# A change to a kernel

A Trainium2 kernel in raw Bass. Each change is traced through the code before it is run; then its result is given, and at the end why.

## The inputs

From the reference program:

~~~python
kernel_name = 'mk_decoder_preln_d1_seqx_r8_9a05ab'
~~~

The reference program's inputs, by name, type and shape:

~~~text
x: float32 [4, 256, 256]
ctx_512: float32 [4, 256, 64]
L0_attn_Wq: float32 [256, 1024]
L0_attn_Wk: float32 [256, 2048]
L0_attn_Wv: float32 [256, 2048]
L0_attn_Wb: float32 [256, 16]
L0_attn_Wa: float32 [256, 8]
L0_attn_A_log: float32 [8]
L0_attn_dt_bias: float32 [8]
L0_attn_conv_q_w: float32 [1024, 1, 4]
L0_attn_conv_k_w: float32 [2048, 1, 4]
L0_attn_conv_v_w: float32 [2048, 1, 4]
L0_attn_Wg: float32 [256, 1024]
L0_attn_norm_w: float32 [128]
L0_attn_Wo: float32 [1024, 256]
L0_xattn_Wq: float32 [64, 64]
L0_xattn_Wk: float32 [64, 64]
L0_xattn_gamma_raw: float32 []
L0_ffn_gate_w: float32 [8, 256]
L0_ffn_base_gate_up: float32 [256, 1408]
L0_ffn_base_down: float32 [704, 256]
L0_ffn_expert_gate_up: float32 [8, 256, 1408]
L0_ffn_expert_down: float32 [8, 704, 256]
~~~

## The kernel

This version passes the check below. Parts that the changes do not touch are left out, as marked.

~~~python
from contextlib import ExitStack
import numpy as np
import concourse.bass as bass
from concourse import mybir
F32 = mybir.dt.float32
ALU = mybir.AluOpType
ACT = mybir.ActivationFunctionType
P = 128
BATCH, SEQ, HID = 4, 256, 256
T = BATCH * SEQ
KT_H = HID // P
TT_N = T // P
HEADS, DH = 8, 128
STEPS = 64
CH = SEQ // STEPS
MU = 2 * STEPS
BC = BATCH * CH
NB = 32
BLOCKS = MU // NB
# ... lines 20 to 23 left out
TOPK = int(SEQ * 0.3)
ROUNDS = -(-TOPK // 8)
LN_EXP = "natural_log_exp_and_others"
# ... lines 27 to 50 left out
    out["tiles"] = np.broadcast_to(np.arange(SLOT_TILES), (P, SLOT_TILES))
    out["filled"] = np.broadcast_to(P * np.arange(TT_N), (P, TT_N))
    return {k: v.astype(np.float32) for k, v in out.items()}
MASKS = mask_table()
MASK_AT = {}
# ... lines 56 to 60 left out
def some(v):
    return not isinstance(v, int) or v > 0
class Head:
    def __init__(self, h, par, use):
        self.h, self.par, self.use = h, par, use
def run_heads(step):
    head = lambda h: Head(h, h % 2, h // 2) if 0 <= h < HEADS else None
    for s in range(HEADS + 3):
        step(head(s), head(s - 1), head(s - 2), head(s - 3))
def number(A, B, C, E):
# ... lines 71 to 107 stand in the diff
    return out
ORDER = order_table()
AT_ORDER = list(ORDER)
# ... lines 111 to 113 left out
def attention(nc, ctx, t, dram):
    sb, sem = t["sb"], t["sem"]
    masks, gam, gwT = t["masks"], t["gam"], t["gwT"]
    def mask(name, first=0, rows=P):
        at, n = MASK_AT[name]
        return masks[first:first + rows, at:at + n]
    ident, ones = mask("ident"), mask("ones")
    eps, one = (mask("scal")[:, i:i + 1] for i in (3, 4))
# ... lines 122 to 131 left out
    g_sb = sb("g_sb", [P, HEADS, BC // 2])
# ... lines 133 to 140 left out
    sh = [sb(f"sh{i}", [P, 4, BC]) for i in range(2)]
    kT = [sb(f"kT{i}", [P, BATCH, CH, MU]) for i in range(2)]
    qE = [sb(f"qE{i}", [P, BATCH, CH, STEPS]) for i in range(2)]
    vtok = [sb(f"vtok{i}", [P, BATCH, CH, DH]) for i in range(2)]
    mq = [sb(f"mq{i}", [P, BATCH, CH, STEPS]) for i in range(2)]
    gate = [sb(f"gate{i}", [P, T]) for i in range(2)]
    R = sb("R", [P, BATCH, DH])
    U = R
    S = sb("S", [P, BATCH, DH])
# ... lines 150 to 153 left out
    kend = sb("kend", [P, BATCH, CH - 1, DH])
# ... lines 155 to 158 left out
    minus_beta = sb("minus_beta", [P, BC])
# ... lines 160 to 162 left out
    kq = sb("kq", [P, BC, MU + STEPS])
    kraw, qraw = kq[:, :, 0:MU], kq[:, :, MU:MU + STEPS]
    dx = sb("dx", [P, BC, STEPS])
# ... lines 166 to 172 stand in the diff
    P32 = sb("P32", [P, BC, NB])
    XP = sb("XP", [P, BC, STEPS])
    blk = sb("blk", [P, NB, NB])
# ... lines 176 to 181 stand in the diff
    zt = vraw[:, 512:512 + 384].rearrange("p (i n) -> p i n", i=3)
    flat = [w[:, :, :, :].rearrange("p b c n -> p (b c n)") for w in (kT[1], vtok[1], TT[1])]
    hT, kcT = flat[0][0:CTX, 0:T], flat[0][0:CTX, T:2 * T]
    qcT, ctok = flat[1][0:CTX, 0:T], flat[1][:, T:T + 512]
    wqk, wqkT = flat[1][0:CTX, T + 512:T + 640], flat[1][0:CTX, T + 640:T + 768]
# ... lines 187 to 192 stand in the diff
    t["slots_zeroed"] = slots_zeroed
    xn = kq[:, :, :].rearrange("p m c -> p (m c)")[:, 0:2 * T].rearrange("p (n d) -> p n d", n=TT_N)
# ... lines 195 to 222 left out
    g_done = sem("g_done")
# ... lines 224 to 232 left out
    sh_done = sem("sh_done")
    proj_done = sem("proj_done")
    evac_done = sem("evac_done")
# ... lines 236 to 243 stand in the diff
    norm_mm = sem("norm_mm")
    turn_done = sem("turn_done")
# ... lines 246 to 251 left out
    qe_done = sem("qe_done")
    b_mm = sem("b_mm")
    at_done = sem("at_done")
    qk_used = sem("qk_used")
    kend_done = sem("kend_done")
# ... lines 257 to 260 left out
    p64_done = sem("p64_done")
    tt_done = sem("tt_done")
# ... lines 263 to 265 left out
    inv_step = sem("inv_step")
    inv_done = sem("inv_done")
# ... lines 268 to 273 stand in the diff
    u_done = sem("u_done")
    o_mm = sem("o_mm")
    o_done = sem("o_done")
    s_mm = sem("s_mm")
# ... lines 278 to 282 left out
    acc_done = sem("acc_done")
# ... lines 284 to 288 left out
    raised = {"pe": [o_mm, oss_mm, u_mm], "dve": [acc_done, og_step], "act": [osq_done]}
    def raise_once(eng, who):
# ... lines 291 to 297 stand in the diff
            was, wh, wn = AT_ORDER[at]
            pe.wait_ge(left[was], PER_HEAD[was] * wh + wn + 1 + (1 if was == "out" else 0))
    def item_done(eng, kind, h, n):
        eng.wait_ge(b_mm, ORDER[kind, h, n] + 1)
# ... lines 302 to 304 left out
    def sync_program(sp):
# ... lines 306 to 310 left out
        sp.dma_start(rows[:, 0, :], dram["A_log"].rearrange("(a n) -> a n", a=1).to_broadcast([P, HEADS])).then_inc(small_in, 16)
        sp.dma_start(rows[:, 1, :], dram["dt_bias"].rearrange("(a n) -> a n", a=1).to_broadcast([P, HEADS])).then_inc(small_in, 16)
        for i, (w, j) in enumerate((("cq", 0), ("ck", 0), ("ck", 1), ("cv", 0), ("cv", 1))):
            src = dram[w].rearrange("(j h p) a k -> j p h (a k)", p=P, h=HEADS)[j]
# ... lines 315 to 344 left out
        blocks = a_blocks.rearrange("(p x) -> p x", x=NB * NB)
        solved = inverses.rearrange("(p r k i) -> k p r i", k=2, r=HALF, i=NB)
        back = inverses.rearrange("(n q r i) -> q r n i", n=BC, q=BLOCKS, r=NB)
        def gather(B):
            for u in range(2):
                sp.wait_ge(at_done, 8 * B.h + 4 * u + 4)
                for q in range(BLOCKS):
                    rows_ = slice(q * NB, (q + 1) * NB)
                    sp.dma_start(diag[q][:, 8 * u:8 * u + 8, :], aT[rows_, 2 * u:2 * u + 2, :, rows_].rearrange("p b c n -> p (b c) n")).then_inc(a_out, 16)
# ... lines 354 to 374 stand in the diff
                sp.wait_ge(at_done, 8 * HEADS)
                sp.wait_ge(qk_used, 8 * HEADS)
                sp.wait_ge(qe_done, 2 * HEADS)
# ... lines 378 to 381 left out
            if A:
                if A.h >= 2:
                    sp.wait_ge(b_mm, ORDER["gate", A.h - 2, 1] + 1)
                sp.dma_start(wg[A.par][:, :, :], dram["Wg"].rearrange("(k p) (h n) -> h p k n", p=P, n=DH)[A.h]).then_inc(wg_in[A.par], 16)
            if C:
# ... lines 387 to 394 stand in the diff
        run_heads(step)
    PROJ = [1, 2, 0, 3, 4]
    def context_products(pe, first, end):
        mm = nc.tensor.matmul
        if first == 0:
            pe.wait_ge(ctx_in, 48)
        for i in range(first, end):
            bank = bankC[i % 2]
# ... lines 403 to 421 left out
    def context_copies(act, first, end):
        dst = [hT[:, 0:512], hT[:, 512:T], wqkT, qcT[:, 0:512], qcT[:, 512:T], kcT[:, 0:512], kcT[:, 512:T]] \
            + [simout[:, i * 512:(i + 1) * 512] for i in range(4)]
        for i, d in list(enumerate(dst))[first:end]:
            act.wait_ge(ctx_mm, i + 1)
            rows_, cols = d.shape[0], d.shape[1]
            nc.scalar.activation(d, bankC[i % 2][0:rows_, 0:cols], ACT.Copy).then_inc(ctx_used, 1)
    def tensor_program(pe):
        mm = nc.tensor.matmul
# ... lines 431 to 438 left out
        def gate_logits():
            pe.wait_ge(small_in, 16 * 10)
            pe.wait_ge(xnt_done, 4)
            for n in range(BC // 2):
                for kt in range(KT_H):
                    for i, bc in enumerate((n, n + BC // 2)):
                        last = mm(bankN[i * STEPS:(i + 1) * STEPS, n * 24:(n + 1) * 24], xnT[:, kt, bc * STEPS:(bc + 1) * STEPS], wab[:, kt, :],
                                  start=kt == 0, stop=kt == 1)
# ... lines 447 to 454 stand in the diff
                    out = bankC[i][:, k * 64:(k + 1) * 64]
                    if k < 3:
                        last = mm(out, mask(("cum", "rest", "ones")[k], i * STEPS, STEPS), gf[half_, :], start=True, stop=True)
                    else:
                        for j, m in enumerate(("even", "odd")):
                            last = mm(out, mask(m, i * STEPS, STEPS), beta_sb[half_, j, :, :].rearrange("p h n -> p (h n)"),
                                      start=j == 0, stop=j == 1)
            last.then_inc(scal_mm, 1)
        def proj(A, p):
# ... lines 464 to 470 left out
            for kt in range(KT_H):
                last = mm(bankA[p % 2][:, :], wbuf[A.par][:, kt, wblk, :], xnT[:, kt, (p % 2) * 512:(p % 2 + 1) * 512],
                          start=kt == 0, stop=kt == 1)
            last.then_inc(proj_done, 1)
        def gates(B, i, bank):
            if i == 0:
                pe.wait_ge(wg_in[B.par], 16 * (B.use + 1))
# ... lines 478 to 488 stand in the diff
                pe.wait_ge(osums_turned, A.h - 2)
            elif i == 0 and A.h:
                pe.wait_ge(sums_done, 6 * A.h)
            elif i == 0:
                pe.wait_ge(sp_step, 1)
            if i == 4:
                pe.wait_ge(sums_done, 6 * A.h + 4)
            at = i % 4 * P
            for q in range(4):
                last = mm(bankN[32 * q:32 * q + 32, at:at + P], ones[:, 0:32],
                          sq[i % 2].rearrange("p (c t) -> p c t", t=P)[:, :, 32 * q:32 * q + 32], start=True, stop=True)
            last.then_inc(norm_mm, 1)
# ... lines 501 to 509 stand in the diff
            if kind == "out":
                out_proj(X, n, bank).then_inc(b_mm, 1)
                return
            if kind in ("pair", "vtok", "kend"):
                b = n
                if b == 0 and kind != "kend":
                    pe.wait_ge(silu_done, 10 * h + {"pair": 6, "vtok": 10}[kind])
                if kind == "kend":
                    pe.wait_ge(kt_copied, 4 * h + 4)
                for c in range(2 if kind == "pair" else CH):
# ... lines 520 to 524 left out
                    else:
                        at = (b * CH + c) * MU
                        last = nc.tensor.transpose(out, vraw[:, at:at + MU], ident)
                last.then_inc(b_mm, 1)
                return
            if kind == "p32":
# ... lines 531 to 536 stand in the diff
            elif kind == "p64":
                pe.wait_ge(x32_done, 2 * h + n + 1)
            else:
                pe.wait_ge(p64_done, 2 * h + n + 1)
            for k in range(BC // 2):
# ... lines 542 to 544 left out
                if kind == "p32":
                    for g in range(2):
                        src, out = slice(2 * g * NB, (2 * g + 1) * NB), slice((2 * g + 1) * NB, (2 * g + 2) * NB)
                        last = mm(bank[out, k * NB:(k + 1) * NB], a_m[src, out], X1[src, m, :], start=True, stop=True)
                elif kind == "t32":
                    for g in range(2):
                        src, out = slice((2 * g + 1) * NB, (2 * g + 2) * NB), slice(2 * g * NB, (2 * g + 1) * NB)
# ... lines 552 to 618 left out
        def out_proj(E, n, bank):
# ... lines 620 to 622 left out
            for k in range(2):
                tile = 2 * n + k
                last = mm(bank[:, k * HID:(k + 1) * HID], og[:, tile * P:(tile + 1) * P], wo[E.par][:, :], start=True, stop=True)
            return last
# ... lines 627 to 633 stand in the diff
            fill(FIRST)
            if E:
                out_sums(E)
            s = number(A, B, C, E)
# ... lines 638 to 644 stand in the diff
                    context_products(pe, slot, slot + 1)
                if s == HEADS + 1 and 2 <= slot < 2 + TT_N:
                    mix_turn(slot - 2)
                if A and 6 <= slot < 10:
                    norm(A, slot - 6)
                if s == 0 and slot == 0:
                    gate_logits()
                if A and slot < 10:
# ... lines 653 to 659 stand in the diff
        a = nc.scalar.activation
# ... lines 661 to 669 left out
        a(rstd[:, :], lnv[:, :], ACT.Exp, scale=-0.5).then_inc(rstd_done, 1)
        for n in range(4):
            act.wait_ge(xnt_mm, n + 1)
            a(xnT[:, :, 2 * n * P:(2 * n + 2) * P].rearrange("p k (m c) -> p m k c", m=2),
              (bankB + [bankN])[n][:, :].rearrange("p (m k c) -> p m k c", m=2, k=2), ACT.Copy).then_inc(xnt_done, 1)
        n1, n2 = BC // 2 * HEADS, BC // 2 * HEADS * 2
        def gate_values():
            act.wait_ge(z_mm, 1)
            act.wait_ge(small_in, 160)
            a(zs[:, :, :], bankN[:, 0:BC // 2 * 24].rearrange("p (n c) -> p n c", c=24), ACT.Copy).then_inc(sp_step, 1)
            act.wait_ge(sp_step, 3)
            a(zt[:, 1, 0:n1], zt[:, 1, 0:n1], ACT.Exp).then_inc(sp_step, 1)
            act.wait_ge(sp_step, 4)
            a(zt[:, 1, 0:n1], zt[:, 1, 0:n1], ACT.Ln, bias=one).then_inc(sp_step, 1)
# ... lines 684 to 695 stand in the diff
                act.wait_ge(silu_done, 10 * A.h + p - 1)
# ... lines 697 to 699 left out
            a(y[p % 2][:, :, :].rearrange("p b t -> p (b t)"), bankA[p % 2][:, :], ACT.Copy,
              scale=cwh[A.par][:, cb, 3:4]).then_inc(evac_done, 1)
        def silu(A, p):
# ... lines 703 to 713 left out
            src, chunks, j = y[half][:, :, :].rearrange("p b t -> p (b t)"), slice(half * 8, half * 8 + 8), (0, 1, 0, 0, 1)[p // 2]
# ... lines 715 to 720 left out
            if p // 2 <= 2:
                src = src.rearrange("p (m t) -> p m t", t=STEPS)
            a(out, src, ACT.Silu).then_inc(silu_done, 1)
        def gates(B, i, bank):
# ... lines 725 to 740 stand in the diff
            if i == 0 and (not isinstance(A.h, int) or A.h >= 2):
                act.wait_ge(oss_mm, A.h - 1)
            act.wait_ge(silu_done, 10 * A.h + (4 if i < 4 else 6))
            src = kraw[:, 4 * i:4 * i + 4, :] if i < 4 else qraw[:, (i - 4) * 8:(i - 3) * 8, :]
            a(sq[i % 2].rearrange("p (m c) -> p m c", m=4 if i < 4 else 8), src, ACT.Square).then_inc(sq_done, 1)
# ... lines 746 to 750 left out
        def sigmoids():
            act.wait_ge(simb_in, 16)
            act.wait_ge(at_done, 8 * HEADS)
# ... lines 754 to 757 left out
            a(t["am"], t["simb"], ACT.Sigmoid, scale=1.0 / 16).then_inc(sig_done, 1)
            act.wait_ge(gam_done, 3)
            act.wait_ge(sig_done, 1)
            a(t["am"], t["am"], ACT.Copy, scale=gam[:, 2:3]).then_inc(sig_done, 1)
        def keep_k(B):
            for b in range(BATCH):
                if b == 0:
                    act.wait_ge(silu_done, 10 * B.h + 4)
                if b == 0 and (not isinstance(B.h, int) or B.h >= 2):
                    act.wait_ge(ks_mm, 3 * (B.h - 1))
# ... lines 768 to 779 stand in the diff
                return
            if kind == "vtok":
# ... lines 782 to 804 left out
            else:
                a(tt[0:64, ms, 64:128], full[0:64, :, :], ACT.Copy).then_inc(tt_done, 1)
        def scan(C, slot):
            c, ph = slot // 3, slot % 3
            if ph == 2:
                act.wait_ge(o_mm, 4 * C.h + c + 2)
# ... lines 811 to 815 left out
                a(oT[:, :, c * STEPS:(c + 1) * STEPS], bankC[1][:, 0:BATCH * STEPS].rearrange("p (b t) -> p b t", b=BATCH),
                  ACT.Copy).then_inc(o_done, 1)
# ... lines 818 to 839 stand in the diff
                    sigmoids()
                if A and 2 <= slot:
                    silu(A, slot - 2)
                if A and 5 <= slot <= 10:
# ... lines 844 to 852 stand in the diff
        raise_once(dve, "dve")
# ... lines 854 to 861 left out
        for n in range(TT_N):
            v.tensor_scalar(xn[:, n, :], acc[:, n, :], mv[:, n, 0:1], rstd[:, n:n + 1], ALU.subtract, ALU.mult).then_inc(xn_done, 1)
# ... lines 864 to 886 left out
        def conv(A, p, taps):
            cb = PROJ[p // 2]
            src = bankA[p % 2][:, :].rearrange("p (b t) -> p b t", b=2)
# ... lines 890 to 896 left out
        def topk(n, first, end):
            w = simw[n % 2][:, :]
            for k in range(first, end):
                if k == 0:
                    dve.wait_ge(sim_in[n % 2], 16 * (n // 2 + 1))
                if some(2 * ROUNDS * n + k):
                    dve.wait_ge(topk_step, 2 * ROUNDS * n + k)
                if k == 2 * ROUNDS - 1:
                    at = (TOPK - 1) % 8
                    ins = v.tensor_copy(thr[:, n:n + 1], m8[:, at:at + 1])
                elif k % 2 == 0:
                    ins = v.max(out=m8[:, :], in_=w)
                else:
                    ins = v.match_replace(out=w, in_to_replace=m8[:, :], in_values=w, imm_value=-3.0e38)
                ins.then_inc(topk_step, 1)
        def norm_sum(A, i):
# ... lines 913 to 925 left out
            else:
# ... lines 927 to 933 stand in the diff
            v.reciprocal(beta_n[:, :], ksum[:, :]).then_inc(beta_step, 1)
            dve.wait_ge(beta_step, 3 * A.h + 1)
            v.scalar_tensor_tensor(out=minus_beta[:, :], in0=beta_n[:, :], scalar=-1.0, in1=scal[:, :, 3, :][:, A.h, :], op0=ALU.mult,
                                   op1=ALU.mult).then_inc(beta_step, 1)
# ... lines 938 to 972 stand in the diff
            for g in range(2):
                rows_ = slice(2 * g * NB, (2 * g + 1) * NB)
                v.transpose(X1[rows_, :, :], tt[rows_, :, rows_]).then_inc(x1_done, 1)
        def scan(C, slot):
            c, ph = slot // 3, slot % 3
            h, par = C.h, C.par
            if ph == 0 and c > 0:
                if some(3 * h + c):
                    dve.wait_ge(ks_mm, 3 * h + c)
                for b in range(BATCH):
                    v.scalar_tensor_tensor(out=R[:, b, :], in0=bankC[0][:, b * P:(b + 1) * P],
                                           scalar=sh[par][:, 0, b * CH + c:b * CH + c + 1], in1=vtok[par][:, b, c, :],
                                           op0=ALU.mult, op1=ALU.add).then_inc(r_done, 1)
# ... lines 986 to 1019 left out
        def out_rms(E):
# ... lines 1021 to 1024 left out
            v.scalar_tensor_tensor(out=factor[:, :], in0=turned[:, 0:2 * P].rearrange("p (n r) -> p n r", r=32)[:, :, 0], scalar=1.0 / DH, in1=qn[:, E.h, :],
                                   op0=ALU.mult, op1=ALU.add).then_inc(osums_done, 1)
        def out_add(E, n, bank):
            if n == 0:
                dve.wait_ge(factor_done, E.h + 1)
            for k in range(2):
                tile = 2 * n + k
                last = v.scalar_tensor_tensor(out=acc[:, tile, :], in0=bank[:, k * HID:(k + 1) * HID],
                                              scalar=factor[:, tile:tile + 1], in1=acc[:, tile, :], op0=ALU.mult, op1=ALU.add)
            last.then_inc(acc_done, 1)
# ... lines 1035 to 1041 stand in the diff
            fill(FIRST)
            if E:
                out_rms(E)
            s, tiles = number(A, B, C, E), tiles_of(number(A, B, C, E))
            for slot in range(12):
# ... lines 1047 to 1053 left out
                    scan(C, slot)
                if A and 1 <= slot <= 10:
# ... lines 1056 to 1062 stand in the diff
                    gamma_parts()
                    topk(tiles[1], 0, 2 * ROUNDS)
# ... lines 1065 to 1070 left out
                if A and slot == 10:
                    norm_sum(A, 0)
# ... lines 1073 to 1079 stand in the diff
                out_gate(C)
        run_heads(step)
    def gpsimd_program(pool):
# ... lines 1083 to 1086 left out
        def start(A):
            h = A.h
            if not isinstance(h, int) or h >= 2:
                if some(30 * (h - 1)):
# ... lines 1091 to 1103 stand in the diff
                pool.wait_ge(vtok_done, 4 * A.h)
            g.tensor_tensor(kn[:, :], ksum[:, :], half.to_broadcast([P, BC]), ALU.pow).then_inc(kn_done, 1)
# ... lines 1106 to 1124 stand in the diff
                pool.wait_ge(r_done, 12 * (h - 1))
                pool.wait_ge(u_done, 4 * (h - 1))
                pool.wait_ge(s_done, 12 * (h - 1))
            g.tensor_copy(sh[A.par][:, 0:3, :].rearrange("p a k -> p (a k)"),
                          scal[:, :, 0:3, :].rearrange("p h a k -> p h (a k)")[:, h, :])
            g.tensor_copy(sh[A.par][:, 3, :], beta_n[:, :]).then_inc(sh_done, 1)
        def q_decay(A):
# ... lines 1132 to 1138 stand in the diff
                g.tensor_tensor(qE[A.par][:, 2 * i:2 * i + 2, :, :].rearrange("p b c t -> p (b c) t"), qraw[:, i * 8:(i + 1) * 8, :],
                                ex[:, i * 8:(i + 1) * 8, :], ALU.mult).then_inc(qe_done, 1)
        def clear(B):
            if B.h == 1:
                pool.wait_ge(sim_out, 64)
            elif B.h >= 2:
                pool.wait_ge(u_mm, 4 * (B.h - 1) + 1)
            stale = TT[B.par][:, :, :, 3 * NB:].rearrange("p b c n -> p (b c) n")
            g.memset(stale if B.h >= 2 else TT[B.par][:, :, :, :].rearrange("p b c n -> p (b c n)"), 0.0).then_inc(tt_zero, 1)
        def unit(B):
            n = 3 + 2 * (NB - 1) - 1
            if B.h:
                pool.wait_ge(inv_out, 32 * B.h)
            g.memset(inv[:, :, :], 0.0).then_inc(inv_step, 1)
            pool.wait_ge(inv_step, n * B.h + 1)
            for k in range(2):
                half_ = inv[k * STEPS:(k + 1) * STEPS, :, :]
                g.affine_select(out=half_, in_=half_, pattern=[[-2, HALF], [1, NB]], compare_op=ALU.not_equal, fill=1.0, base=-k,
                                channel_multiplier=0).then_inc(inv_step, 1)
            pool.wait_ge(inv_step, n * B.h + 3)
        def invert(B):
            n = 3 + 2 * (NB - 1) - 1
            pool.wait_ge(blk_in, 32 * (B.h + 1))
            for j in range(NB - 1):
# ... lines 1163 to 1165 left out
                g.tensor_tensor(step_term, inv[:, 0:r, j:j + 1].to_broadcast([P, r, k]), blk[:, j:j + 1, j + 1:].to_broadcast([P, r, k]),
                                ALU.mult).then_inc(inv_step, 1)
# ... lines 1168 to 1178 stand in the diff
                invert(B)
            if A:
                if A.h == 0:
# ... lines 1182 to 1192 stand in the diff
FFH = FF // 2
FT = -(-FF // P)
# ... lines 1195 to 1198 left out
def feed_forward(nc, t, dram):
    sb, sem, acc, thr = t["sb"], t["sem"], t["acc"], t["thr"]
# ... lines 1201 to 1204 left out
    at, _ = MASK_AT["ident"]
    ident = masks[:, at:at + P]
    at, _ = MASK_AT["scal"]
# ... lines 1208 to 1210 left out
    tile_no, filled = (masks[:, MASK_AT[n][0]:MASK_AT[n][0] + MASK_AT[n][1]] for n in ("tiles", "filled"))
# ... lines 1212 to 1226 left out
    slot = sb("f_slot", [P, 2, TT_N], mybir.dt.uint32)
# ... lines 1228 to 1232 left out
    back = [sb(f"f_back{i}", [P, HID]) for i in range(4)]
# ... lines 1234 to 1236 left out
    aT = sb("f_actT", [P, 2, FT, P])
# ... lines 1238 to 1313 left out
        for par in range(2):
# ... lines 1315 to 1329 left out
    def tensor_program(pe):
        mm = nc.tensor.matmul
# ... lines 1332 to 1350 left out
        def gate_up(job, xt, e, part):
            for c in (2 * part, 2 * part + 1):
                at = (c % 2) * FF + (c // 2) * FFH
# ... lines 1354 to 1367 left out
        def turn_job(job, par, e, products, turn=None):
# ... lines 1369 to 1398 left out
        first = base(0, 0)
# ... lines 1400 to 1456 left out
        def copy_t(job, par, turn=None):
# ... lines 1458 to 1468 left out
        def turn_job(job, par, turn=None):
# ... lines 1470 to 1659 left out
        t["sem"] = lambda name: ctx.enter_context(nc.semaphore(name))
# ... lines 1661 to 1668 left out
            t["sb"] = lambda name, shape, dt=F32: first.enter_context(nc.sbuf_tensor(name, shape, dt))
            one = attention(nc, first, t, dram)
        t["sb"] = keep
        two = feed_forward(nc, t, dram)
# ... lines 1673 to 1699 left out
def kernel(**inputs):
# ... lines 1701 to 1706 left out
    for short, name in NAMES.items():
# ... lines 1708 to 1711 left out
        dram[short] = nc.dram_tensor(f"in_{short}", a.shape, _mybir.dt.from_np(a.dtype), kind="ExternalInput").ap()
    table = _np.concatenate([MASKS[k] for k in MASKS], axis=1)
    arrays["in_masks"] = table
    dram["masks"] = nc.dram_tensor("in_masks", table.shape, F32, kind="ExternalInput").ap()
    dram["sim"] = nc.dram_tensor("similarities", (TT_N, P, SEQ), F32, kind="Internal").ap()
    dram["slots_x"] = nc.dram_tensor("slots_x", (SLOT_TILES, P, HID), F32, kind="Internal").ap()
    dram["slots_y"] = nc.dram_tensor("slots_y", (JOBS, P, HID), F32, kind="Internal").ap()
    dram["out"] = nc.dram_tensor("out_0", (BATCH, SEQ, HID), F32, kind="ExternalOutput").ap()
# ... lines 1720 to 1722 left out
~~~

## The check

Each version is built for the chip and then run in the instruction-level simulator with its race detector on. The run must end, and the outputs must be finite and agree with the reference within bounds. A version can fail by a data race, a semaphore race, a deadlock, NaN or inf, wrong values, a read of memory that it has not written, or a refusal by the build. The simulator fills memory that was never written with NaN and refuses most reads of bytes that still belong to an earlier tile.

## Change 1, to the kernel above

~~~diff
--- before.py
+++ after.py
@@ -71,37 +71,35 @@
     return A.h if A else B.h + 1 if B else C.h + 2 if C else E.h + 3
 def four(kind):
     return [(kind, b) for b in range(BATCH)]
-FIRST, LAST = "first", "last"
+FIRST, BLOCKS_64, LAST = "first", "blocks of 64", "last"
 FILL = {FIRST: {"B": [("pair", n) for n in range(BC // 2)]},
-        0: {"A": [("dx", 0), ("dx", 1), ("ex", 0), ("ex", 1)]},
         1: {"E": [("out", 0)], "B": [("vtok", 0)]},
         2: {"B": [("vtok", 1)]},
         3: {"B": [("vtok", 2)]},
-        4: {"E": [("out", 1)]},
+        4: {"E": [("out", 1)], "B": [("gate", 0)]},
         5: {"B": [("vtok", 3)]},
         6: {"B": [("kend", 0)]},
         7: {"E": [("out", 2)]},
         8: {"B": [("kend", 1)]},
-        9: {"B": [("gate", 0)]},
+        9: {"B": [("kend", 2), ("gate", 1)]},
         10: {"B": [("p32", 0), ("p32", 1)], "E": [("out", 3)]},
-        11: {"B": [("t32", 0), ("t32", 1), ("kend", 2)]},
-        LAST: {"B": [("x32", 0), ("x32", 1), ("gate", 1), ("p64", 0), ("p64", 1), ("t64", 0), ("t64", 1)]}}
-PLACES = [FIRST] + list(range(12)) + [LAST]
+        11: {"B": [("t32", 0), ("t32", 1)]},
+        BLOCKS_64: {"B": [("x32", 0), ("x32", 1)]},
+        LAST: {"B": [("p64", 0), ("p64", 1), ("t64", 0), ("t64", 1)]}}
+PLACES = [FIRST] + list(range(12)) + [BLOCKS_64, LAST]
 LAG = {"A": 0, "B": 1, "C": 2, "E": 3}
 B_BANKS = 3
-FIRST_DECAYS = 3
-def items_at(place, step):
-    table = FILL[place]
-    if step == 0:
-        table = FILL[0] if place == FIRST_DECAYS else {} if place == 0 else table
-    return table.items()
+SCALARS_AT = 3
+EXP_AT = {0: 7, 1: 2}
+def items_at(place):
+    return FILL.get(place, {}).items()
 def tiles_of(step):
     return [] if step < 2 else [step - 2] if step < HEADS else [HEADS - 2, HEADS - 1] if step == HEADS else []
 def order_table():
     out = {}
     for step in range(HEADS + 3):
         for place in PLACES:
-            for stage, items in items_at(place, step):
+            for stage, items in items_at(place):
                 if 0 <= step - LAG[stage] < HEADS:
                     for kind, n in items:
                         out[kind, step - LAG[stage], n] = len(out)
@@ -166,7 +164,8 @@
     ex = sb("ex", [P, BC, STEPS])
     dm = sb("dm", [P, BC, STEPS])
     y = [sb(f"y{i}", [P, 2, SEQ]) for i in range(2)]
-    gm = sb("gm", [P, BC // 2, STEPS])
+    g_sums = sb("g_sums", [P, 4, HEADS, BC])
+    g_cols, g_rows = g_sums[:, 0, :, :], g_sums[:, 1, :, :].rearrange("p h n -> p (h n)")
     aT = sb("aT", [P, BATCH, CH, MU])
     TT = [sb(f"TT{i}", [P, BATCH, CH, MU]) for i in range(2)]
     X1 = sb("X1", [P, BC, NB])
@@ -176,6 +175,7 @@
     inv = sb("inv", [P, HALF, NB])
     term = sb("term", [P, 136])
     a_blocks = nc.dram_tensor("a_blocks", (BC * BLOCKS * NB * NB,), F32, kind="Internal").ap()
+    sums = nc.dram_tensor("sums", (HEADS * BC * STEPS,), F32, kind="Internal").ap()
     inverses = nc.dram_tensor("inverses", (BC * BLOCKS * NB * NB,), F32, kind="Internal").ap()
     bankA, bankB, bankN, bankC = t["banks"][0:2], t["banks"][2:5], t["banks"][5], t["banks"][6:8]
     zs = vraw[:, 0:BC // 2 * 24].rearrange("p (n c) -> p n c", c=24)
@@ -187,6 +187,7 @@
     simout = flat[2]
     simw = [sb(f"simw{i}", [P, SEQ]) for i in range(2)]
     m8 = sb("m8", [P, 8])
+    dr = sb("dr", [P, BC, STEPS])
     thr = t["thr"]
     zero = oT[:, 0, :]
     zero_done, slots_zeroed = sem("zero_done"), sem("slots_zeroed")
@@ -236,8 +237,14 @@
     conv_step = sem("conv_step")
     silu_done = sem("silu_done")
     gate_done = sem("gate_done")
-    gm_done = sem("gm_done")
-    dx_done = sem("dx_done")
+    rows_mm = sem("rows_mm")
+    rows_done = sem("rows_done")
+    rows_out = sem("rows_out")
+    cols_done = sem("cols_done")
+    dr_in = sem("dr_in")
+    ex_in = sem("ex_in")
+    dr_step = sem("dr_step")
+    fold_done = sem("fold_done")
     ex_done = sem("ex_done")
     dm_done = sem("dm_done")
     sq_done = sem("sq_done")
@@ -268,6 +275,7 @@
     inv_out = sem("inv_out")
     x1_done = sem("x1_done")
     tt_in = sem("tt_in")
+    tt_odd = sem("tt_odd")
     ks_mm = sem("ks_mm")
     r_done = sem("r_done")
     u_mm = sem("u_mm")
@@ -291,7 +299,7 @@
         for n in raised[who]:
             eng.sem_inc(n, 1)
     left = {"pair": qk_used, "kend": kend_done, "vtok": vtok_done, "p32": p32_done, "t32": t32_done, "x32": x32_done,
-            "p64": p64_done, "t64": tt_done, "dx": dx_done, "ex": ex_done, "out": acc_done, "gate": gate_done}
+            "p64": p64_done, "t64": tt_done, "out": acc_done, "gate": gate_done}
     def bank_free(pe, kind, h, n):
         at = ORDER[kind, h, n] - B_BANKS
         if at >= 0:
@@ -354,21 +362,38 @@
             sp.wait_ge(a_out, 32 * BLOCKS * (B.h + 1))
             for k in range(2):
                 sp.dma_start(blk[k * STEPS:(k + 1) * STEPS, :, :].rearrange("p r i -> p (r i)"), blocks).then_inc(blk_in, 16)
+        halves = sums.rearrange("(i p t) -> i p t", i=2, t=STEPS)
+        def rows_to(A_h, out, done):
+            for i in range(2):
+                src = halves[i][A_h * BC // 2:(A_h + 1) * BC // 2, :].rearrange("(a n) t -> a (n t)", a=1)
+                sp.dma_start(out[:, i * BC // 2:(i + 1) * BC // 2, :].rearrange("p n t -> p (n t)"),
+                             src.to_broadcast([P, BC // 2 * STEPS])).then_inc(done, 16)
+        def difference_rows(h):
+            if h:
+                sp.wait_ge(dm_done, h)
+            rows_to(h, dr, dr_in)
+        def decay_rows(h):
+            if h:
+                sp.wait_ge(qe_done, 2 * h)
+            rows_to(h, ex, ex_in)
         def scatter(B):
             sp.wait_ge(inv_done, B.h + 1)
             for k in range(2):
                 sp.dma_start(solved[k], inv[k * STEPS:(k + 1) * STEPS, :, :]).then_inc(inv_out, 16)
             sp.wait_ge(inv_out, 32 * (B.h + 1))
             sp.wait_ge(tt_zero, B.h + 1)
-            for q in range(BLOCKS):
+            for q in (0, 2, 1, 3):
                 rows_ = slice(q * NB, (q + 1) * NB)
-                sp.dma_start(TT[B.par][rows_, :, :, rows_].rearrange("p b c n -> p (b c) n"), back[q]).then_inc(tt_in, 16)
+                sp.dma_start(TT[B.par][rows_, :, :, rows_].rearrange("p b c n -> p (b c) n"),
+                             back[q]).then_inc(tt_odd if q % 2 else tt_in, 16)
         def step(A, B, C, E):
+            s = number(A, B, C, E)
             if B:
                 gather(B)
+            if s == 1:
+                decay_rows(1)
             if A and A.h < HEADS - 1:
                 loads(A.h + 1)
-            s = number(A, B, C, E)
             if 2 <= s <= HEADS:
                 tile_in(s - 1)
             if s == HEADS:
@@ -387,8 +412,19 @@
                 if C.h >= 2:
                     sp.wait_ge(b_mm, ORDER["out", C.h - 2, 3] + 1)
                 sp.dma_start(wo[C.par][:, :], dram["Wo"].rearrange("(h p) n -> h p n", p=P)[C.h]).then_inc(wo_in[C.par], 16)
+            if s == 0:
+                sp.wait_ge(rows_done, 1)
+                for i in range(2):
+                    sp.dma_start(halves[i], g_rows[0:HEADS * BC // 2, i * STEPS:(i + 1) * STEPS]).then_inc(rows_out, 16)
+                sp.wait_ge(rows_out, 32)
+                difference_rows(0)
+                decay_rows(0)
+            if A and A.h < HEADS - 1:
+                difference_rows(A.h + 1)
             if B:
                 scatter(B)
+            if A and 1 <= A.h < HEADS - 1:
+                decay_rows(A.h + 1)
             if s == 1:
                 tiles_out()
                 tile_in(0)
@@ -447,8 +483,13 @@
             last.then_inc(z_mm, 1)
         def scalar_products():
             pe.wait_ge(g_done, 1)
+            gf = g_sb[:, :, :].rearrange("p h n -> p (h n)")
+            for i in range(2):
+                half_ = slice(i * STEPS, (i + 1) * STEPS)
+                last = mm(bankC[0][0:HEADS * BC // 2, 256 + i * STEPS:256 + (i + 1) * STEPS], gf[half_, :],
+                          mask("upto", i * STEPS, STEPS), start=True, stop=True)
+            last.then_inc(rows_mm, 1)
             pe.wait_ge(beta_done, 1)
-            gf = g_sb[:, :, :].rearrange("p h n -> p (h n)")
             for k in range(4):
                 for i in range(2):
                     half_ = slice(i * STEPS, (i + 1) * STEPS)
@@ -478,11 +519,6 @@
             for kt in range(KT_H):
                 last = mm(bank[:, :], wg[B.par][:, kt, :], xnT[:, kt, i * 512:(i + 1) * 512], start=kt == 0, stop=kt == 1)
             return last
-        def decays(A, kind, i, bank):
-            pe.wait_ge(gm_done, A.h + 1)
-            half_ = slice(i * STEPS, (i + 1) * STEPS)
-            return mm(bank[:, :], mask("rest" if kind == "dx" else "ones", i * STEPS, STEPS),
-                      gm[half_, :, :].rearrange("p n t -> p (n t)"), start=True, stop=True)
         def norm(A, i):
             pe.wait_ge(sq_done, 6 * A.h + i + 1)
             if i == 0 and A.h >= 3:
@@ -501,9 +537,6 @@
         def item(kind, n, X):
             h, par, bank = X.h, X.par, bankB[bank_of(kind, X.h, n)]
             bank_free(pe, kind, h, n)
-            if kind in ("dx", "ex"):
-                decays(X, kind, n, bank).then_inc(b_mm, 1)
-                return
             if kind == "gate":
                 gates(X, n, bank).then_inc(b_mm, 1)
                 return
@@ -531,6 +564,8 @@
                 pe.wait_ge(at_done, 8 * h + 4 * n + 4)
                 pe.wait_ge(x1_done, 2 * h + 2)
             elif kind == "t32":
+                if n == 0:
+                    pe.wait_ge(tt_odd, 8 * BLOCKS * (h + 1))
                 pe.wait_ge(p32_done, 2 * h + n + 1)
             elif kind == "x32":
                 pe.wait_ge(t32_done, 2 * h + n + 1)
@@ -627,7 +662,7 @@
         def step(A, B, C, E):
             stages = {"A": A, "B": B, "C": C, "E": E}
             def fill(place):
-                for stage, items in items_at(place, number(A, B, C, E)):
+                for stage, items in items_at(place):
                     if stages[stage]:
                         for kind, n in items:
                             item(kind, n, stages[stage])
@@ -638,7 +673,7 @@
             for slot in range(12):
                 if C:
                     scan(C, slot)
-                if s == 0 and slot == FIRST_DECAYS:
+                if s == 0 and slot == SCALARS_AT:
                     scalar_products()
                 fill(slot)
                 if s == 1 and slot < 11:
@@ -653,7 +688,9 @@
                     proj(A, slot)
                 if A and slot == 11:
                     norm(A, 4)
-                    norm(A, 5)
+            fill(BLOCKS_64)
+            if A:
+                norm(A, 5)
             fill(LAST)
         run_heads(step)
     def scalar_program(act):
@@ -684,12 +721,15 @@
             a(eA[:, :], rows[:, 0, :], ACT.Exp).then_inc(sp_step, 1)
             a(zt[:, 2, 0:n2].rearrange("p (n c) -> p n c", c=16), zs[:, :, 0:16], ACT.Exp, scale=-1.0).then_inc(sp_step, 1)
         def scalar_values():
+            act.wait_ge(rows_mm, 1)
+            a(g_rows[0:HEADS * BC // 2, :], bankC[0][0:HEADS * BC // 2, 256:256 + 2 * STEPS], ACT.Copy).then_inc(rows_done, 1)
             act.wait_ge(scal_mm, 1)
             for i in range(2):
                 v = bankC[i][:, 0:256].rearrange("p (i h n) -> p i h n", i=4, h=HEADS)
                 ns = slice(i * BC // 2, (i + 1) * BC // 2)
                 a(scal[:, :, 0:3, ns].rearrange("p h i n -> p i h n"), v[:, 0:3, :, :], ACT.Exp).then_inc(scal_done, 1)
                 a(scal[:, :, 3, ns], v[:, 3, :, :], ACT.Copy).then_inc(scal_done, 1)
+                a(g_cols[:, :, ns], v[:, 0, :, :], ACT.Copy).then_inc(cols_done, 1)
         def evac(A, p):
             act.wait_ge(proj_done, K_PROJ * A.h + p + 1)
             if some(10 * A.h + p - 1):
@@ -725,16 +765,15 @@
             if B.h >= 2:
                 act.wait_ge(og_step, B.h)
             a(gate[B.par][:, i * 512:(i + 1) * 512], bank[:, :], ACT.Silu).then_inc(gate_done, 1)
-        def decays(A, kind, i, bank):
-            if kind == "dx" and i == 0:
-                nc.scalar.preload_act_table_set(LN_EXP)
-                if A.h:
-                    act.wait_ge(at_done, 8 * A.h)
-                    act.wait_ge(dm_done, 2 * A.h)
-            if kind == "ex" and i == 0 and A.h:
-                act.wait_ge(qe_done, 2 * A.h)
-            a((dx if kind == "dx" else ex)[:, i * 8:(i + 1) * 8, :].rearrange("p n t -> p (n t)"), bank[:, :],
-              ACT.Exp).then_inc(dx_done if kind == "dx" else ex_done, 1)
+        def decays(A):
+            nc.scalar.preload_act_table_set(LN_EXP)
+            act.wait_ge(ex_in, 32 * (A.h + 1))
+            a(ex[:, :, :], ex[:, :, :], ACT.Exp).then_inc(ex_done, 1)
+        def pair_decays(A):
+            act.wait_ge(dr_step, 2 * A.h + 2)
+            if A.h:
+                act.wait_ge(qk_used, 8 * A.h)
+            a(dm[:, :, :], dr[:, :, :], ACT.Exp).then_inc(dm_done, 1)
         def square(A, i):
             if i >= 2:
                 act.wait_ge(norm_mm, 6 * A.h + i - 1)
@@ -768,12 +807,19 @@
                     item_done(act, "kend", B.h - 2, 2)
                 a(kT[B.par][:, b, :, :], kraw[:, b * CH:(b + 1) * CH, :], ACT.Copy).then_inc(kt_copied, 1)
         def item(kind, n, B):
-            if kind not in ("vtok", "p32", "t32", "x32", "p64", "t64", "dx", "ex", "gate"):
+            if kind not in ("vtok", "p32", "t32", "x32", "p64", "t64", "kend", "gate"):
                 return
             item_done(act, kind, B.h, n)
             bank = bankB[bank_of(kind, B.h, n)]
-            if kind in ("dx", "ex"):
-                decays(B, kind, n, bank)
+            if kind == "kend":
+                if n == 0:
+                    act.wait_ge(sh_done, B.h + 1)
+                if B.h:
+                    act.wait_ge(s_mm, 3 * (B.h - 1) + n + 1)
+                for b in range(BATCH):
+                    at = b * CH + n
+                    last = a(kend[:, b, n, :], bank[:, b * P:(b + 1) * P], ACT.Copy, scale=sh[B.par][:, 1, at:at + 1])
+                last.then_inc(kend_done, 1)
                 return
             if kind == "gate":
                 gates(B, n, bank)
@@ -818,22 +864,29 @@
         def step(A, B, C, E):
             stages = {"A": A, "B": B, "C": C, "E": E}
             def fill(place):
-                for stage, items in items_at(place, number(A, B, C, E)):
+                for stage, items in items_at(place):
                     if stages[stage]:
                         for kind, n in items:
                             item(kind, n, stages[stage])
+            s = number(A, B, C, E)
             fill(FIRST)
+            if A and s not in EXP_AT:
+                decays(A)
             if B:
                 keep_k(B)
-            s = number(A, B, C, E)
             for slot in range(12):
+                if A and s not in EXP_AT and slot == 0:
+                    pair_decays(A)
                 if C:
                     scan(C, slot)
                 if s == 0 and slot == 0:
                     gate_values()
                 fill(slot)
-                if s == 0 and slot == FIRST_DECAYS:
+                if s == 0 and slot == SCALARS_AT:
                     scalar_values()
+                if slot == EXP_AT.get(s, -1):
+                    decays(A)
+                    pair_decays(A)
                 if s == 1 and slot < 11:
                     context_copies(act, slot, slot + 1)
                 if s == HEADS and slot == 7:
@@ -844,9 +897,10 @@
                     square(A, slot - 5)
                 if A and slot < 10:
                     evac(A, slot)
-            fill(LAST)
+            fill(BLOCKS_64)
             if C:
                 out_square(C, A.h if A else HEADS - 1)
+            fill(LAST)
         run_heads(step)
     def vector_program(dve):
         v = nc.vector
@@ -927,7 +981,7 @@
                 v.tensor_scalar(qn[:, A.h, :], got, 1e-24, DH * EPS, ALU.max, ALU.mult).then_inc(sums_done, 2)
         def fold_beta(A):
             if some(A.h):
-                dve.wait_ge(dm_done, 2 * A.h)
+                dve.wait_ge(fold_done, A.h)
                 dve.wait_ge(sh_done, A.h)
             dve.wait_ge(sums_done, 6 * A.h + 4)
             dve.wait_ge(scal_done, 5)
@@ -938,35 +992,25 @@
             dve.wait_ge(beta_step, 3 * A.h + 2)
             v.tensor_tensor(beta_n[:, :], beta_n[:, :], scal[:, :, 3, :][:, A.h, :], ALU.mult).then_inc(beta_step, 1)
         def item(kind, n, B):
-            b = n
-            if kind not in ("pair", "kend", "out"):
+            if kind not in ("pair", "out"):
                 return
             item_done(dve, kind, B.h, n)
             bank = bankB[bank_of(kind, B.h, n)][:, :]
             if kind == "out":
                 out_add(B, n, bank)
                 return
-            if kind == "pair":
-                b, cs = n // 2, slice(n % 2 * 2, n % 2 * 2 + 2)
-                both = bank[:, 0:2 * (MU + STEPS)].rearrange("p (c x) -> p c x", c=2)
-                if n == 0:
-                    dve.wait_ge(dm_done, 2 * B.h + 2)
-                v.tensor_tensor(aT[:, b, cs, :].rearrange("p c (t j) -> p c t j", j=2), both[:, :, 0:MU].rearrange("p c (t j) -> p c t j", j=2),
-                                dx[:, 2 * n:2 * n + 2, :].rearrange("p c (n a) -> p c n a", a=1).to_broadcast([P, 2, STEPS, 2]),
-                                ALU.mult).then_inc(at_done, 1)
-                if n == 0 and B.h >= 2:
-                    dve.wait_ge(o_mm, 4 * (B.h - 1) + 1)
-                v.tensor_tensor(mq[B.par][:, b, cs, :], both[:, :, MU:MU + STEPS], dm[:, 2 * n:2 * n + 2, :], ALU.mult).then_inc(qk_used, 1)
-            else:
-                if n == 0:
-                    dve.wait_ge(sh_done, B.h + 1)
-                if B.h:
-                    dve.wait_ge(s_mm, 3 * (B.h - 1) + n + 1)
-                v.tensor_tensor(kend[:, :, n, :], bank.rearrange("p (b n) -> p b n", b=BATCH),
-                                sh[B.par][:, 1, :].rearrange("p (b c a) -> p b c a", b=BATCH, a=1)[:, :, n, :].to_broadcast([P, BATCH, DH]),
-                                ALU.mult).then_inc(kend_done, 1)
+            b, cs = n // 2, slice(n % 2 * 2, n % 2 * 2 + 2)
+            both = bank[:, 0:2 * (MU + STEPS)].rearrange("p (c x) -> p c x", c=2)
+            if n == 0:
+                dve.wait_ge(fold_done, B.h + 1)
+            v.tensor_tensor(aT[:, b, cs, :].rearrange("p c (t j) -> p c t j", j=2), both[:, :, 0:MU].rearrange("p c (t j) -> p c t j", j=2),
+                            dx[:, 2 * n:2 * n + 2, :].rearrange("p c (n a) -> p c n a", a=1).to_broadcast([P, 2, STEPS, 2]),
+                            ALU.mult).then_inc(at_done, 1)
+            if n == 0 and B.h >= 2:
+                dve.wait_ge(o_mm, 4 * (B.h - 1) + 1)
+            v.tensor_tensor(mq[B.par][:, b, cs, :], both[:, :, MU:MU + STEPS], dm[:, 2 * n:2 * n + 2, :], ALU.mult).then_inc(qk_used, 1)
         def turn_blocks(B):
-            dve.wait_ge(tt_in, 16 * BLOCKS * (B.h + 1))
+            dve.wait_ge(tt_in, 8 * BLOCKS * (B.h + 1))
             if B.h:
                 item_done(dve, "p32", B.h - 1, 1)
             tt = TT[B.par][:, :, :, :].rearrange("p b c n -> p (b c) n")
@@ -1035,7 +1079,7 @@
         def step(A, B, C, E):
             stages = {"A": A, "B": B, "C": C, "E": E}
             def fill(place):
-                for stage, items in items_at(place, number(A, B, C, E)):
+                for stage, items in items_at(place):
                     if stages[stage]:
                         for kind, n in items:
                             item(kind, n, stages[stage])
@@ -1056,7 +1100,9 @@
                     conv(A, slot - 1, (2, 3))
                 fill(slot)
                 if tiles and slot == 0:
-                    topk(tiles[0], 0, 8)
+                    topk(tiles[0], 0, 5 if A else 8)
+                if A and tiles and slot == 2:
+                    topk(tiles[0], 5, 9)
                 if not A and tiles and slot == 5:
                     topk(tiles[0], 8, 2 * ROUNDS)
                 if not A and tiles and slot == 9:
@@ -1073,7 +1119,7 @@
                     fold_beta(A)
                 if A and slot == 11:
                     if tiles:
-                        topk(tiles[0], 8, 2 * ROUNDS)
+                        topk(tiles[0], 9, 2 * ROUNDS)
                     norm_sum(A, 1)
             fill(LAST)
             if C:
@@ -1091,13 +1137,6 @@
                     pool.wait_ge(conv_step, 30 * (h - 1))
             g.tensor_copy(cwh[A.par][:, :, :].rearrange("p a k -> p (a k)"),
                           cw[:, :, :, :].rearrange("p h a k -> p h (a k)")[:, h, :]).then_inc(cwh_done, 1)
-            if some(4 * h):
-                item_done(pool, "ex", h - 1, 1)
-            if h == 0:
-                pool.wait_ge(g_done, 1)
-            g.tensor_tensor(gm[:, :, :], g_sb[:, h, :].rearrange("p (n a) -> p n a", a=1).to_broadcast([P, BC // 2, STEPS]),
-                            mask("upto").rearrange("p (a n) -> p a n", a=1).to_broadcast([P, BC // 2, STEPS]),
-                            ALU.mult).then_inc(gm_done, 1)
         def norm(A):
             pool.wait_ge(sums_done, 6 * A.h + 4)
             if some(4 * A.h):
@@ -1106,19 +1145,23 @@
         def out_rms(E):
             pool.wait_ge(osums_done, E.h + 1)
             g.tensor_tensor(factor[:, :], factor[:, :], minus_half.to_broadcast([P, TT_N]), ALU.pow).then_inc(factor_done, 1)
-        def decays(A):
-            h = A.h
-            pool.wait_ge(dx_done, 2 * h + 2)
-            if some(4 * h):
-                pool.wait_ge(qk_used, 8 * h)
-            g.tensor_tensor(dm[:, :, :], dx[:, :, :], mask("seen").rearrange("p (a n) -> p a n", a=1).to_broadcast([P, BC, STEPS]),
-                            ALU.mult).then_inc(dm_done, 1)
+        def differences(h):
+            pool.wait_ge(dr_in, 32 * (h + 1))
+            if h == 0:
+                pool.wait_ge(cols_done, 2)
+            g.tensor_tensor(dr[:, :, :], dr[:, :, :], g_cols[:, h, :].rearrange("p (n a) -> p n a", a=1).to_broadcast([P, BC, STEPS]),
+                            ALU.subtract).then_inc(dr_step, 1)
+            pool.wait_ge(dr_step, 2 * h + 1)
+            g.affine_select(out=dr[:, :, :], in_=dr[:, :, :], pattern=[[0, BC], [2, STEPS]], compare_op=ALU.is_ge, fill=-1000.0, base=1,
+                            channel_multiplier=-1).then_inc(dr_step, 1)
         def fold_beta(A):
             h = A.h
-            pool.wait_ge(dm_done, 2 * h + 1)
+            pool.wait_ge(dm_done, h + 1)
             pool.wait_ge(beta_step, 3 * h + 3)
-            g.tensor_tensor(dx[:, :, :], dx[:, :, :], minus_beta[:, :].rearrange("p (n a) -> p n a", a=1).to_broadcast([P, BC, STEPS]),
-                            ALU.mult).then_inc(dm_done, 1)
+            if h:
+                pool.wait_ge(at_done, 8 * h)
+            g.tensor_tensor(dx[:, :, :], dm[:, :, :], minus_beta[:, :].rearrange("p (n a) -> p n a", a=1).to_broadcast([P, BC, STEPS]),
+                            ALU.mult).then_inc(fold_done, 1)
         def scalars(A):
             h = A.h
             if not isinstance(h, int) or h >= 2:
@@ -1132,7 +1175,7 @@
             for i in range(2):
                 pool.wait_ge(silu_done, 10 * A.h + 5 + i)
                 if i == 0:
-                    pool.wait_ge(ex_done, 2 * A.h + 2)
+                    pool.wait_ge(ex_done, A.h + 1)
                     if not isinstance(A.h, int) or A.h >= 2:
                         if some(4 * (A.h - 1)):
                             pool.wait_ge(o_mm, 4 * (A.h - 1) + 1)
@@ -1168,11 +1211,15 @@
                 pool.wait_ge(inv_step, n * B.h + 2 * j + 4)
                 g.tensor_tensor(inv[:, 0:r, j + 1:], inv[:, 0:r, j + 1:], step_term, ALU.add).then_inc(inv_done if j == NB - 2 else inv_step, 1)
         def step(A, B, C, E):
-            if B:
+            if B and B.h:
                 clear(B)
                 unit(B)
             if A:
                 start(A)
+            if A and A.h == 0:
+                clear(A)
+                unit(A)
+                differences(0)
             if E:
                 out_rms(E)
             if B:
@@ -1182,11 +1229,12 @@
                     pool.wait_ge(scal_done, 4)
                     g.tensor_scalar(scal[:, :, 0, :], scal[:, :, 0, :], -1.0, None, ALU.mult).then_inc(scal_done, 1)
                     pool.wait_ge(scal_done, 5)
-                decays(A)
                 fold_beta(A)
                 norm(A)
                 scalars(A)
                 q_decay(A)
+                if A.h < HEADS - 1:
+                    differences(A.h + 1)
         run_heads(step)
     return {"sync": sync_program, "pe": tensor_program, "act": scalar_program, "dve": vector_program, "pool": gpsimd_program}
 FF = 704
~~~

### Trace

1. The hunks, in order.
- Order table: the "dx" and "ex" items go. "gate" 0 moves to slot 4; "kend" 2 and "gate" 1 move to slot 9. New place `BLOCKS_64` holds "x32". `EXP_AT = {0: 7, 1: 2}`.
- SBUF: `gm` is replaced by `g_sums` [128, 4, 8, 16], viewed as `g_cols` and `g_rows`. New `dr` [128, 16, 64]. New DRAM `sums`.
- Semaphores: `gm_done` and `dx_done` go, nine are added; `left` loses two kinds.
- Sync: `rows_to`, `difference_rows`, `decay_rows`; the scatter is split over `tt_in` and `tt_odd`; `g_rows` is stored to `sums`.
- Tensor: two matmuls into `bankC[0]` columns 256:384; `decays` removed; "t32" waits on `tt_odd`; `fill(BLOCKS_64)` precedes `norm(A, 5)`.
- Scalar: copies into `g_rows` and `g_cols`; new `decays`, `pair_decays`; takes over "kend"; `out_square` moves ahead of `fill(LAST)`.
- Vector: waits on `fold_done`; `tt_in` halved; `topk` ranges split.
- GpSimd: `gm` removed; `differences`; `fold_beta` reads `dm`; `clear` and `unit` of head 0 move to step 0.

2. Space and shapes. `gm` held 2048 bytes per partition and `g_sums` holds 4·8·16·4 = 2048. `dr` adds 4096. The total cannot be formed, since allocations are left out. `sums` has 8192 elements, `halves[i]` is [64, 64]. The matmul takes `gf[half_, :]` [64, 64] as stationary and writes partitions 0:64, row index h·8+n, so `A_h * BC // 2` picks rows 8h:8h+8, 512 contiguous elements, broadcast. The width of "upto" was 64 in `gm`. The shapes agree.

3. Does the bank `bankC[0]` collide in step 0? Tensor program:
`last = mm(bankC[0][0:HEADS * BC // 2, 256 + i * STEPS:256 + (i + 1) * STEPS], gf[half_, :], ...)`, then `last.then_inc(rows_mm, 1)`, then `pe.wait_ge(beta_done, 1)`, then eight groups into `out = bankC[i][:, k * 64:(k + 1) * 64]`, and `last.then_inc(scal_mm, 1)`.
Scalar program: `act.wait_ge(rows_mm, 1)`, then `a(g_rows[...], bankC[0][0:HEADS * BC // 2, 256:256 + 2 * STEPS], ACT.Copy).then_inc(rows_done, 1)`, and only then `act.wait_ge(scal_mm, 1)`.
The copy reads bank 6, partitions 0:64, columns 256:384. The groups with i = 0, k = 0..3 write bank 6, partitions 0:128, columns 0:256. Quadrants 0 and 1 are shared. The copy is released by `rows_mm`. The matmuls are released by `beta_done` alone. The whole of `scalar_products` is printed, and it holds no wait on `rows_done`; the only such wait is on the sync queue.

4. Could `beta_done` order the pair indirectly? Its producer is in lines left out. If it is raised without depending on the copy, the copy and the writes overlap. A direct wait on the copy would be a wait on `rows_done`, a new name whose every use stands in the diff. In the passing version `scalar_values` began with `act.wait_ge(scal_mm, 1)`, so `beta_done` was raised before anything in `scalar_values`; the diff does not move it. Nothing orders the read against the writes. The Trainium skill, "PSUM — Partial Sum Buffer", states that two engines on one bank and quadrant collide even at disjoint columns, and that guards go by bank and quadrant, not by address. This is an unordered bank conflict, met at step 0, slot 3.

5. The two new matmuls themselves: i = 0 takes operands from partitions 0:64, i = 1 from 64:128, and both write bank 6, partitions 0:64, back to back without a wait. The same page says two TensorE writes from different row tiles of one tiling mode into one bank and quadrant also raise the collision. The existing loop sends half i to `bankC[i]`, separate banks; the new loop does not. This second conflict comes just before the one in step 4. The `start=True` of the second clears bits only, and both are single matmuls, so accumulation is unharmed.

6. The `dr` chain. `difference_rows(0)` follows `sp.wait_ge(rows_out, 32)` and raises `dr_in` to 32. `differences(0)` waits for 32 and `cols_done` 2, and raises `dr_step` to 1, then 2. `pair_decays` head 0 waits `dr_step` 2 and raises `dm_done` to 1. `difference_rows(1)` waits `dm_done` 1, `dr_in` reaches 64. Head 3: `dr_in` 128, `dr_step` 7 then 8, wait 2·3+2 = 8. Head 7: 256, 16, 16. The overwrite of `dm` is held by `act.wait_ge(qk_used, 8 * A.h)`; Pool's read of `dm` precedes `fold_done`, which the pair items of that head wait on, so `qk_used` covers it. The counts close.

7. The `ex` chain. `decay_rows(0)` gives `ex_in` 32; `decays` head 0 at slot 7 raises `ex_done` 1; `q_decay` waits `A.h + 1`. `decay_rows(1)` in step 1 waits `qe_done` 2 and gives 64; heads 2..7 are issued in steps 1..6 behind `qe_done` 4..14. Each refill waits for the readers, which wait for the in-place Exp. No shared count can be met early.

8. `dx`. `fold_beta` on Pool waits `dm_done` h+1, `beta_step` 3h+3 and `at_done` 8h, and raises `fold_done` once per head. Vector waits `fold_done` B.h+1 before the pairs and A.h before rewriting `minus_beta`. The mask on `dx` is new: `affine_select` keeps 2t+1−p ≥ 0 and fills −1000, whose Exp is 0. Whether this equals "seen" depends on the mask table, left out.

9. Scatter. q = 0, 2 give `tt_in` 32 per head, and 8·4·(h+1) = 32(h+1); `turn_blocks` reads rows 0:32 and 64:96, blocks 0 and 2. q = 1, 3 give `tt_odd` 32, waited at "t32" n = 0. Both match.

10. Deadlock in step 0? Pool now runs `clear(A)`, `unit(A)`, `differences(0)`, which needs `cols_done` from the scalar slot 3 and `dr_in` from sync. Sync waits `rows_done` after `loads(1)` and the `wg` load. `start(A)` stands first, so `cwh_done` is raised. `g_done` and `beta_done` have producers left out. The scalar slot 7 waits `dr_step` 2, available after slot 3. `inv_step` counts are unchanged: `unit` head 0 reaches 3, and `invert` follows in step 1. No cycle shows in the printed lines.

11. "kend" on the scalar engine keeps both waits. In slot 9 "kend" 2 waits `s_mm` 3(h−1)+3; the matmul behind it is in the tensor `scan`, left out, which precedes `fill(slot)` in each slot. The four copies write disjoint `kend[:, b, n, :]` and raise `kend_done` once, three per head as before. A PSUM source with an SBUF pointer `scale` is legal. "x32" at `BLOCKS_64` is filled on tensor and scalar; vector ignores that kind, so its missing `fill` costs nothing.

12. `topk`: TOPK 76, ROUNDS 10, 20 steps. With A: 0:5, 5:9, 9:20. Without A, step 8: 0:8, 8:20. The ranges are contiguous, so `topk_step` is met throughout.

13. Weighing. The SBUF and DRAM chains close by their counts. Two conflicts on bank 6 remain, both in step 0, slot 3: the pair of row-tile writes, and the scalar read of columns 256:384 against the tensor writes of columns 0:256 with no semaphore between them. The lack of order holds on every schedule. The space growth of 4 KiB and the mask equivalence rest on unseen lines and are only possibilities. The forecast is a data race, a PSUM bank conflict on `bankC[0]`.

Verdict before the run: it fails with a data race (chance of passing: 27 in 100).

### Result

The version failed with a data race.

~~~text
PsumBankConflict: PSUM bank conflict (core 0): PE WRITE(bank6) and the earlier PE WRITE(bank6) both use PSUM bank 6, partitions 0-31, and nothing orders them: the earlier instruction is PE instruction #55 and engine PE is only synchronized with PE instructions through #50. PSUM collision: two Tensor Engine matmuls from different row tiles (stationary operands at SBUF partitions 0 and 64, tiling mode 64x64) write the same PSUM bank quadrant (partitions 0-63 and 0-63) without ordering. The PE array runs different row tiles of one tiling mode concurrently; on trn2 this is NRT error 1004 (PSUM_COLLISION) at 4 or more fp32 columns per matmul and silently wrong sums at 1-2 columns.
Prior Instruction I-628 :  PE Matmult wait:S[g_done]>=1 out=[dt.float32@bank6_set+256:[[512, 64], [1, 64]]] in=[dt.float32@masks_set+896:[[1072, 64], [1, 64]], dt.float32@g_sb_set:[[64, 64], [1, 64]]] start_tensor_calc=True stop_tensor_calc=True tile_size=(64, 64) tile_position=(0, 0) 
Current Instruction I-629 :  PE Matmult out=[dt.float32@bank6_set+320:[[512, 64], [1, 64]]] in=[dt.float32@masks_set+69504:[[1072, 64], [1, 64]], dt.float32@g_sb_set+4096:[[64, 64], [1, 64]]] start_tensor_calc=True stop_tensor_calc=True tile_size=(64, 64) tile_position=(64, 0)  update:S[rows_mm]++1
~~~

## Trying a fix

Step 5 found this: I-628 and I-629, row tiles 0 and 64, both write bank6. A repair can give each half its own `bankC[i]`, as the `k` loop does. Step 3's unordered scalar read is the same slip, so the tensor queue can also wait on `rows_done`.

~~~diff
--- before.py
+++ after.py
@@ -414,5 +414,5 @@
                 sp.dma_start(wo[C.par][:, :], dram["Wo"].rearrange("(h p) n -> h p n", p=P)[C.h]).then_inc(wo_in[C.par], 16)
             if s == 0:
-                sp.wait_ge(rows_done, 1)
+                sp.wait_ge(rows_done, 2)
                 for i in range(2):
                     sp.dma_start(halves[i], g_rows[0:HEADS * BC // 2, i * STEPS:(i + 1) * STEPS]).then_inc(rows_out, 16)
@@ -487,7 +487,8 @@
             for i in range(2):
                 half_ = slice(i * STEPS, (i + 1) * STEPS)
-                last = mm(bankC[0][0:HEADS * BC // 2, 256 + i * STEPS:256 + (i + 1) * STEPS], gf[half_, :],
+                last = mm(bankC[i][0:HEADS * BC // 2, 256:256 + STEPS], gf[half_, :],
                           mask("upto", i * STEPS, STEPS), start=True, stop=True)
             last.then_inc(rows_mm, 1)
+            pe.wait_ge(rows_done, 2)
             pe.wait_ge(beta_done, 1)
             for k in range(4):
@@ -723,5 +724,7 @@
         def scalar_values():
             act.wait_ge(rows_mm, 1)
-            a(g_rows[0:HEADS * BC // 2, :], bankC[0][0:HEADS * BC // 2, 256:256 + 2 * STEPS], ACT.Copy).then_inc(rows_done, 1)
+            for i in range(2):
+                a(g_rows[0:HEADS * BC // 2, i * STEPS:(i + 1) * STEPS], bankC[i][0:HEADS * BC // 2, 256:256 + STEPS],
+                  ACT.Copy).then_inc(rows_done, 1)
             act.wait_ge(scal_mm, 1)
             for i in range(2):
~~~

Row tile 0 now writes only bank 6 and row tile 64 only bank 7, and both copies finish before the next matmuls touch either bank. `rows_done` reaches 2, which the tensor and sync queues await. The scalar copies need only `rows_mm`, raised before the new wait, so no cycle appears. No space is added. The remaining risk is a fault in the mask, the moved items or left-out waits that the build-time order hid; it is moderate. Chance of passing: 74 in 100.

The patched version passed the check.

The pass confirms the separate banks and the wait on `rows_done` together; the patched version was not run on a chip, and neither of the two was tested alone. The scalar read is not the same slip as the row-tile writes, as the try has it: it is a separate conflict, between two engines. It cures the row-tile fault and orders the scalar copies before the later products. It gives up any overlap of those copies with the `k` loop's first products. The wait could equally stand just after `pe.wait_ge(beta_done, 1)`.

## Why change 1 failed

The Trainium skill, "PSUM — Partial Sum Buffer", states that TensorE writes from different row tiles of one tiling mode into one bank and quadrant collide unless synchronised; at 64 fp32 columns a trn2 chip would raise error 1004. Before the change, `bankC[i]` kept the two halves apart in the `k` loop, and `act.wait_ge(scal_mm, 1)` held the scalar reads behind all those products.

The trace in hindsight. Step 5 decided it, and steps 3 and 4 named the second conflict. Step 13 listed both without choosing between them; the run stopped at the row-tile pair and never reached the scalar read, so that conflict was not shown by a run of its own. Steps 2, 4, 8, 10 and 11 rested on left-out lines. The build accepted the 4096 added bytes, and the pass of the patched version bears out the mask, the counts and the freedom from deadlock in the simulator.

To carry over. When a change adds matmuls that run on different row tiles (here, operands starting at SBUF partitions 0 and 64), check that those writing the same 32-partition PSUM quadrant go to different banks or have a semaphore between them; disjoint columns and queue order on TensorE are not enough.
